# A change to a kernel

A Trainium2 kernel in raw Bass. Each change is traced through the code before it is run; then its result is given, and at the end why.

## The inputs

From the reference program:

~~~python
kernel_name = 'mk_xattn_seq_d2_seqx_r4_8b08bb'
~~~

The reference program's inputs, by name, type and shape:

~~~text
x: float32 [8, 112, 512]
ctx_2048: float32 [8, 375, 512]
mask_BxS2_bf1: bool [8, 375]
L0_xattn_ln1_w: float32 [512]
L0_xattn_ln1_b: float32 [512]
L0_xattn_q_w: float32 [512, 512]
L0_xattn_q_b: float32 [512]
L0_xattn_k_w: float32 [512, 512]
L0_xattn_k_b: float32 [512]
L0_xattn_v_w: float32 [512, 512]
L0_xattn_v_b: float32 [512]
L0_xattn_cproj_w: float32 [512, 512]
L0_xattn_cproj_b: float32 [512]
L0_xattn_ln2_w: float32 [512]
L0_xattn_ln2_b: float32 [512]
L0_xattn_fc_w: float32 [512, 2048]
L0_xattn_fc_b: float32 [2048]
L0_xattn_proj_w: float32 [2048, 512]
L0_xattn_proj_b: float32 [512]
L1_xattn_ln1_scale: float32 [512]
L1_xattn_ln1_offset: float32 [512]
L1_xattn_wq1: float32 [512, 2048]
L1_xattn_bq1: float32 [2048]
L1_xattn_wk1: float32 [512, 2048]
L1_xattn_bk1: float32 [2048]
L1_xattn_wv1: float32 [512, 2048]
L1_xattn_bv1: float32 [2048]
L1_xattn_wo1: float32 [2048, 512]
L1_xattn_bo1: float32 [512]
L1_xattn_bias_k1: float32 [1, 1, 16, 128]
L1_xattn_bias_v1: float32 [1, 1, 16, 128]
L1_xattn_ln2_scale: float32 [512]
L1_xattn_ln2_offset: float32 [512]
L1_xattn_wq2: float32 [512, 2048]
L1_xattn_bq2: float32 [2048]
L1_xattn_wk2: float32 [512, 2048]
L1_xattn_bk2: float32 [2048]
L1_xattn_wv2: float32 [512, 2048]
L1_xattn_bv2: float32 [2048]
L1_xattn_wo2: float32 [2048, 512]
L1_xattn_bo2: float32 [512]
L1_xattn_bias_k2: float32 [1, 1, 16, 128]
L1_xattn_bias_v2: float32 [1, 1, 16, 128]
L1_xattn_ln_mlp_scale: float32 [512]
L1_xattn_ln_mlp_offset: float32 [512]
L1_xattn_w_fc1: float32 [512, 2048]
L1_xattn_b_fc1: float32 [2048]
L1_xattn_w_fc2: float32 [2048, 512]
L1_xattn_b_fc2: float32 [512]
~~~

## The kernel

This version passes the check below. Parts that the changes do not touch are left out, as marked.

~~~python
from contextlib import ExitStack
import concourse.bass as bass
from concourse import mybir
F32 = mybir.dt.float32
F32R = mybir.dt.float32r
U8 = mybir.dt.uint8
ACT = mybir.ActivationFunctionType
ALU = mybir.AluOpType
AX_X = mybir.AxisListType.X
ds = bass.ds
P = 128
NB = 8
LQ = 112
LK = 375
KW = LK + 1
D = 512
DT = D // P
ROWS = NB * LQ
RT = ROWS // P
HALF = ROWS // 2
KEY_TILES = [(0, 128), (128, 128), (256, LK - 256)]
GROUPS = 4
PAIRS = NB // 2
QUADS = NB // 4
NT = 4
SUB0 = 4
HD0, HD1 = 32, 128
# ... lines 28 to 34 left out
C_BQ0, C_BK0, C_BV0, C_FC0, C_FC1, C_LN = 0, 4, 8, 12, 28, 44
N_CA = C_LN + 8 * 5
# ... lines 37 to 44 left out
SQUARE = 32
BANDS = 4
BAND = LQ // BANDS
BLOCKS = 12
FIRST_PIECES, LATE_PIECES = range(6), {1: (6,), 3: (7,)}
LAST_PIECE_PARTS = {2: (0, 2), 3: (2, DT)}
CHUNK_MAX = 512
# ... lines 52 to 57 left out
        self.layer, self.sub = layer, sub
        self.tile0, self.unit0, self.batch0 = tile0, unit0, batch0
# ... lines 60 to 77 left out
class Place:
    def __init__(self, att, a, group, pair, parity, final=False):
        self.att, self.a, self.group, self.pair, self.parity = att, a, group, pair, parity
        self.b = 2 * pair + parity
        self.swap = isinstance(self.b, int) and self.b == NB - 1
        self.final_pair = final
        self.final = final and self.swap
        self.head = all(isinstance(i, int) and i == 0 for i in (group, pair))
        blocks = a * GROUPS + group
        self.batch = att.batch0 + blocks * NB + self.b
        self.same_parity = att.batch0 // 2 + blocks * PAIRS + pair
        self.block = blocks
        self.tile = self.batch * NT
        self.unit = att.units_before(self.tile)
        self.loads = isinstance(self.b, int) and self.b == att.loading and (group > 0 or not att.layer and not self.head)
# ... lines 93 to 98 left out
        self.block_b = B_V0 if att.layer == 0 else B_L1 + 2 + PER_LAYER * a + group
    def next(self):
        if self.swap:
            return Place(self.att, self.a, self.group + 1, 0, 0)
        if self.parity:
            return Place(self.att, self.a, self.group, self.pair + 1, 0, self.final_pair)
        return Place(self.att, self.a, self.group, self.pair, 1, self.final_pair)
    def before(self):
        if self.parity:
            return Place(self.att, self.a, self.group, self.pair, 0, self.final_pair)
        if self.head:
            return None
        if isinstance(self.pair, int) and self.pair == 0:
            return Place(self.att, self.a, self.group - 1, PAIRS - 1, 1)
        return Place(self.att, self.a, self.group, self.pair - 1, 1)
    def key(self, t):
        if t < NT:
            return self, t
        return None if self.final else (self.next(), t - NT)
    def after(self, batches):
        if batches == 0:
            return self
        return None if self.final else self.next().after(batches - 1)
# ... lines 122 to 134 stand in the diff
    eng.wait_ge(sem, value)
def build(nc, x_in, ctx_in, kd_in_all, mask_in, blocks_a, blocks_b, vec_a, vec_b, value_rows, value_bias_rows, row_bias, eye, out):
    q_scr = nc.dram_tensor("q_scratch", [GROUPS, NT, P, NB * P], F32).ap()
    o_scr = nc.dram_tensor("o_scratch", [GROUPS, NB, P, NT * LQ], F32).ap()
    ctx_scr = nc.dram_tensor("context", [NB, P, DT * KW], F32).ap()
    kd_scr = nc.dram_tensor("context_by_key_halves", [NB, DT, P, 2 * 3 * P], F32).ap()
    turned_scr = nc.dram_tensor("turned_probabilities", [2, P, BLOCKS * P], F32).ap()
    pex_scr = nc.dram_tensor("extra_probability", [2 * GROUPS, NB, NT * P], F32).ap()
    with ExitStack() as ctx:
        def sb(name, shape, dt=F32):
            return ctx.enter_context(nc.sbuf_tensor(name, shape, dt))
        def sem(name):
            return ctx.enter_context(nc.semaphore(name))
        x = sb("x", [P, RT, D])
        ident = sb("ident", [P, P])
        col_a = sb("col_a", [P, N_CA])
        col_b = sb("col_b", [P, 2 * N_CB1])
        xk = [sb(f"xk_{s}", [P, 32], F32R) for s in ("hi", "lo")]
        bias_row = sb("bias_row", [P, D])
        with ExitStack() as first_use:
            def passing(name, shape, dt=F32):
# ... lines 156 to 174 stand in the diff
        w = [[sb(f"w_{s}_{h}", [P, DT, D], F32R) for h in ("hi", "lo")] for s in "ab"]
        cs = [[sb(f"cs{i}_{h}", [P, 3 * CHUNK_MAX], F32R) for h in ("hi", "lo")] for i in range(2)]
        q_all = sb("q", [P, 4 * NT * P], F32R)
        q_by_layer = [[[q_all[:, (2 * i + h) * n:(2 * i + h + 1) * n] for h in range(2)] for i in range(2)]
                      for n in (NT * LQ, NT * P)]
        q = q_by_layer[0]
# ... lines 181 to 193 stand in the diff
        o = [o_all[:, D * i:D * (i + 1)] for i in range(2)]
        o_head = [o_all[:, HALF * i:HALF * (i + 1)].rearrange("p (b r) -> p b r", b=4) for i in range(2)]
# ... lines 196 to 199 left out
        max_neg, prob_sum, prob_rcp = (row_columns[:, 3 * RT + 4 * i:3 * RT + 4 * i + 4] for i in range(3))
# ... lines 201 to 203 left out
        ps_s = [bank(f"ps_s{i}") for i in range(2)]
        ps_t = [bank(f"ps_t{i}") for i in range(2)]
# ... lines 206 to 212 stand in the diff
        vec_t, vec_ev, vec_split, xv_diff = (sem(n) for n in ("vec_t", "vec_ev", "vec_split", "xv_diff"))
        cleared, warm = sem("cleared"), sem("warm")
        w_in = [sem(f"w_in_{s}") for s in "ab"]
# ... lines 216 to 220 left out
        q_mm, q_act, q_hi, q_lo = (sem("q_" + n) for n in ("mm", "act", "hi", "lo"))
        q_out = [sem(f"q_out{i}") for i in range(4)]
        q_in = [sem(f"q_in{i}") for i in range(2)]
        cs_hi, cs_lo = sem("cs_hi"), sem("cs_lo")
        k_mm, k_hi, k_lo, k_extra = sem("k_mm"), sem("k_hi"), sem("k_lo"), sem("k_extra")
        v_mm, v_ev = sem("v_mm"), sem("v_ev")
# ... lines 227 to 234 left out
        early_hi, early_lo = sem("early_hi"), sem("early_lo")
        extra_ev, extra_in, z_term, z_mm, z_ev = (
            sem(n) for n in ("extra_ev", "extra_in", "z_term", "z_mm", "z_ev"))
# ... lines 238 to 244 stand in the diff
        y_mm, x_add = sem("y_mm"), sem("x_add")
        h_mm, h_act, h_hi, h_lo = (sem("h_" + n) for n in ("mm", "act", "hi", "lo"))
        stored = sem("stored")
        act_waited, dve_waited, pool_waited, sp_waited = (sem(n + "_waited") for n in ("act", "dve", "pool", "sp"))
# ... lines 249 to 281 left out
        def pair_of(att, a, group, p, one_batch, final=False):
# ... lines 283 to 303 left out
        def fill(place, t, j):
            kind, *part = (FILL_FIRST if place.head and place.parity == 0 else FILL)[t][j]
            if kind == KEY:
# ... lines 307 to 318 stand in the diff
            last = place.before()
# ... lines 320 to 428 left out
        def _(sp):
            def load_block(slot, n, columns=range(NT)):
                if not exists(slot, n):
                    return
                src = (blocks_a, blocks_b)[slot][ds(n, 1)].rearrange("o p (k n) -> (o p) k n", k=DT)
                for t in columns:
                    wait(sp, w_lo[slot], 4 * (n - 1) + t + 1)
                    part = slice(t * P, (t + 1) * P)
                    sp.dma_start(w_raw[slot][:, :, part], src[:, :, part]).then_inc(w_in[slot], 16)
# ... lines 438 to 448 left out
            def load_context(place):
                wait(sp, cs_lo, DT * (place.batch - 1))
                sp.sem_inc(sp_waited, 1)
                sp.dma_start(ctx_raw[place.parity][:, 0:DT * KW],
                             ctx_in[ds(place.b, 1)].rearrange("o p f -> (o p) f")).then_inc(ctx_in_sem[place.parity], 16)
            def copy_context(b):
                sp.dma_start(ctx_scr[b], ctx_in[b]).then_inc(ctx_out, 16)
# ... lines 456 to 492 left out
            def load_q(place):
                wait(sp, s_mm, place.att.units_before(place.tile - NT))
                n = P if place.att.layer else LQ
                src = q_scr[place.group, :, :, place.b * n:(place.b + 1) * n].rearrange("t p r -> p t r")
                dst = q_by_layer[place.att.layer][place.parity][1].bitcast(F32).rearrange("p (t r) -> p t r", t=NT)
                sp.dma_start(dst, src).then_inc(q_in[place.parity], 16)
            def attend_first():
                def prologue(place):
# ... lines 501 to 516 stand in the diff
                    sp.wait_ge(z_out[i], 16 * 2 * QUADS * (GROUPS * a + group + 1))
# ... lines 518 to 668 left out
        def _(pool):
# ... lines 670 to 695 left out
            def context_lo(place):
                pool.wait_ge(cs_hi, place.batch + 1)
                for c in range(DT):
# ... lines 699 to 715 stand in the diff
                    col = 16 * place.a + NT * place.group + t
                    wait(pool, s_mm, ATT1.units_before(place.tile + t - 1))
# ... lines 718 to 720 left out
                def turned_lo(place):
                    pool.wait_ge(t_hi, turned_batches(place) + 1)
                    for j in range(3):
# ... lines 724 to 744 stand in the diff
                def epilogue(place):
                    split_lo(1, place.block_b + 1)
# ... lines 747 to 764 left out
        def _(act):
# ... lines 766 to 774 left out
            def deviation(e, r):
                act.wait_ge(ln_agg, RT * e + r + 1)
                if isinstance(e, int) and (e, r) == (0, 0):
                    act.wait_ge(warm, 1)
                act.sem_inc(act_waited, 1)
                act.activation(std[:, r:r + 1], mean_var[:, r, 1:2], ACT.Sqrt, bias=eps_column[:, 0:1]).then_inc(ln_std, 1)
# ... lines 781 to 843 left out
            def value_out(place, i):
# ... lines 845 to 847 left out
                act.activation(v[place.parity][0:n, i, :], ps_v[0:n, :], ACT.Identity).then_inc(v_ev, 1)
            def split_q(place):
# ... lines 850 to 855 stand in the diff
                    act.wait_ge(k_mm, tile + 1)
                    wait(act, s_mm, ATT0.units_before(tile - 1))
# ... lines 858 to 876 stand in the diff
                    key_hi(place, 1)
                    for j in range(SUB0):
# ... lines 879 to 885 left out
                def tile(place, t):
# ... lines 887 to 889 left out
                        value_finished(place, t, 0)
# ... lines 891 to 903 stand in the diff
                    split_hi(1, place.block_b + 1, [s], lambda s: (v_mm, 3 * place.batch + 3))
                def mlp_part(place, s):
                    split_hi(0, place.block_a + 1, [s], lambda s: (k_mm, place.tile + NT))
                def final_tile(place, t):
# ... lines 908 to 916 left out
                    if t < 2:
# ... lines 918 to 939 stand in the diff
                        if place.final:
# ... lines 941 to 947 stand in the diff
# ... lines 948 to 1058 left out
            def project(layer, a, group, slot, n, step, x0, norm=None):
# ... lines 1060 to 1063 left out
                if layer == 0:
# ... lines 1065 to 1070 stand in the diff
                    scaled(norm, 4)
# ... lines 1072 to 1125 left out
        def _(dve):
# ... lines 1127 to 1145 left out
            def reciprocal_deviation(e, r):
                dve.wait_ge(ln_std, RT * e + r + 1)
                dve.reciprocal(rstd[:, r:r + 1], std[:, r:r + 1]).then_inc(ln_rstd, 1)
# ... lines 1149 to 1159 stand in the diff
                z = o[r % 2].rearrange("p (k n) -> p k n", k=DT)
# ... lines 1161 to 1226 left out
            def context_hi(place):
                dve.wait_ge(ctx_in_sem[place.parity], 16 * place.same_parity + 16)
                dve.tensor_copy(cs[place.parity][0][:, 0:DT * KW], ctx_raw[place.parity][:, 0:DT * KW]).then_inc(cs_hi, 1)
# ... lines 1230 to 1238 left out
            def split_q(place):
# ... lines 1240 to 1245 stand in the diff
                dve.wait_ge(s_rcp, unit + 1)
                before()
                dve.tensor_scalar(p[rows, 0:LK], p[rows, 0:LK],
                                  prob_rcp[rows, col:col + 1], None, ALU.mult).then_inc(s_norm, 1)
            def attend_first():
# ... lines 1251 to 1258 left out
                def masked_maximum(place, t, j):
                    unit = place.unit + SUB0 * t + j
# ... lines 1261 to 1279 stand in the diff
                    split_lo(0, A_M0, [2])
# ... lines 1281 to 1287 left out
                def prologue(place):
# ... lines 1289 to 1291 left out
                    key_lo(place, 1)
# ... lines 1293 to 1302 stand in the diff
                        for j in range(SUB0):
                            if following:
# ... lines 1305 to 1312 stand in the diff
                                split_lo(1, place.block_b + 1, [PROJECTION_LOW[t, j]])
                            if place.final and (t, j) == (2, 1):
# ... lines 1315 to 1338 stand in the diff
                    dve.wait_ge(k_hi, place.tile + t + 1)
# ... lines 1340 to 1346 left out
                def normalized_1(place, t):
                    buf, col = t % 2, NT * place.parity + t
                    def extra_probability():
                        if t == 0 and not place.head:
                            dve.wait_ge(extra_out[place.parity], 16 * place.pairs)
                        dve.tensor_scalar(extra_p[:, col:col + 1], prob[buf][:, LK:KW], prob_rcp[:, buf:buf + 1], None,
                                          ALU.mult).then_inc(extra_ev, 1)
                    normalize(place.unit + t, prob[buf], buf, extra_probability, slice(0, P))
                    if place.final:
                        return
                    dve.wait_ge(s_norm, place.unit + t + 1)
                    if t == 0:
                        wait(dve, blocks_out, 16 * (turned_batches(place) - (place.head and place.parity)))
                    dve.transpose(image(place).rearrange("p (s j t e) -> p t j s e", s=4, j=3, t=NT)[:, t],
                                  prob[buf][:, 0:BLOCKS * SQUARE].rearrange("p (j s e) -> p j s e", j=3, s=4)).then_inc(block_turn, 1)
# ... lines 1362 to 1458 left out
            def project(layer, a, group, slot, n, step, x0, norm=None):
                if layer == 0:
# ... lines 1461 to 1465 left out
                    scale(3)
# ... lines 1467 to 1473 stand in the diff
                    measure(norm, 5)
# ... lines 1475 to 1492 left out
            def mlp(m, fg, e, x0, norm=None, before=None):
# ... lines 1494 to 1534 left out
                if norm is not None:
# ... lines 1536 to 1543 stand in the diff
        def _(pe):
# ... lines 1545 to 1549 left out
            def turn_row(e, r):
                pe.wait_ge(ln_xhat, RT * e + r + 1)
                wait(pe, ln_act, RT * e + r - 1)
                if isinstance(e, int) and e == 0:
                    pe.wait_ge(vec_ev, 4)
                for c in range(DT):
                    last = pe.transpose(ps_t[r % 2][:, c * P:(c + 1) * P], row_place(e, r)[:, c * P:(c + 1) * P], ident[:])
                last.then_inc(ln_turn, 1)
            def ln(e, x0):
# ... lines 1559 to 1599 left out
            def key(place, t, part=(0, DT)):
                if part[0] == 0:
                    if t == 0:
                        context_ready(place)
                    pe.wait_ge(w_lo[0], 4 * place.block_a + t + 1)
                    if two_key_banks(place, t) and not place.att.layer:
                        pe.wait_ge(q_act, 7)
                    wait(pe, k_lo, place.tile + t - (1 if two_key_banks(place, t) else 0))
                for c in range(*part):
                    if t == 0 and place.att.layer:
                        pe.wait_ge(cs_lo, DT * place.batch + c + 1)
                    last = product(key_bank(place, t)[:, 0:KW],
                                   [w[0][s][:, c, t * P:(t + 1) * P] for s in range(2)],
                                   [cs[place.parity][s][:, c * KW:(c + 1) * KW] for s in range(2)],
                                   c == 0, c == DT - 1)
                if part[1] == DT:
                    last.then_inc(k_mm, 1)
# ... lines 1617 to 1629 left out
            def first_row(r, part=(0, NT)):
                if part[0] == 0:
# ... lines 1632 to 1638 stand in the diff
                        pe.wait_ge(s_max, SUB0 * NT * NB)
                    else:
                        pe.wait_ge(x_add, r - 1)
                for t in range(*part):
                    last = product(first_row_bank(r)[:], [act_t[s][:, t, r * P:(r + 1) * P] for s in range(2)],
# ... lines 1644 to 1650 stand in the diff
                        pe.wait_ge(q_lo, place.batch + 1)
                    wait(pe, s_max, place.unit + SUB0 * t)
                    for i, (q_s, k_s) in enumerate(((0, 0), (0, 1), (1, 0))):
                        for j in range(SUB0):
                            rows = slice(HD0 * j, HD0 * (j + 1))
                            last = pe.matmul(ps_s0[j][0:LQ, 0:KW], q[place.parity][q_s][rows, t * LQ:(t + 1) * LQ],
# ... lines 1657 to 1683 stand in the diff
                    key(place, 1)
# ... lines 1685 to 1687 left out
                def one_batch(place):
                    for t in range(NT):
                        if place.key(t + 1):
# ... lines 1691 to 1698 stand in the diff
                            if kind == VALUE:
                                value(*part)
# ... lines 1701 to 1707 stand in the diff
                    unit, buf = place.unit + t, t % 2
                    pe.wait_ge(k_lo, place.tile + t + 1)
                    pe.wait_ge(k_extra, place.tile + t + 1 - ATT1.tile0)
                    wait(pe, s_exp, unit - 1)
                    product(ps_s[buf][:, 0:KW], [q_by_layer[1][place.parity][s][:, t * P:(t + 1) * P] for s in range(2)],
                            [k[buf][s][:] for s in range(2)], True, True).then_inc(s_mm, 1)
                def last_turned(place, t):
                    pe.wait_ge(s_norm, place.unit + t + 1)
                    if t == 3:
                        pe.wait_ge(last_lo, NT * a + 1)
                    for j, (k0, n) in enumerate(KEY_TILES):
                        last = pe.transpose(last_bank(t)[0:n, j * P:(j + 1) * P], prob[t % 2][:, k0:k0 + n], ident[:])
                    last.then_inc(last_turn, 1)
# ... lines 1721 to 1792 left out
            def project(layer, a, group, slot, n, step, x0, norm=None):
                if layer == 0:
# ... lines 1795 to 1800 stand in the diff
                    turn_row(norm, 4)
# ... lines 1802 to 1860 left out
        rows, columns = weight.shape
# ... lines 1862 to 1904 left out
~~~

## The check

Each version is built for the chip and then run in the instruction-level simulator with its race detector on. The run must end, and the outputs must be finite and agree with the reference within bounds. A version can fail by a data race, a semaphore race, a deadlock, NaN or inf, wrong values, a read of memory that it has not written, or a refusal by the build. The simulator fills memory that was never written with NaN and refuses most reads of bytes that still belong to an earlier tile.

## Change 1, to the kernel above

~~~diff
--- before.py
+++ after.py
@@ -122,13 +122,15 @@
     def split_column(self, t):
         return self.att.split_slots.get((self.b, t)) if isinstance(self.b, int) else None
     def split_own(self, t):
-        return {2: (0, 1), 3: (2, 3)}.get(t, ()) if self.att.layer and self.loads else ()
+        slots = {(2, 1): (0,), (2, 2): (1,), (3, 1): (2,), (3, 2): (3,)}
+        return slots.get((self.b, t), ()) if self.att.layer and self.group > 0 else ()
     def column(self, kind, t):
         if self.att.layer == 0:
             return kind[0] + t
         return N_CB1 * self.a + kind[1] + NT * self.group + t
 ATT0 = Attention(0, SUB0, 0, 0, 0)
 ATT1 = Attention(1, 1, NB * NT, NB * NT * SUB0, NB)
+LAST_0 = Place(ATT0, 0, 0, PAIRS - 1, 1, True)
 def wait(eng, sem, value):
     if isinstance(value, int) and value <= 0:
         return
@@ -156,19 +158,19 @@
                 return first_use.enter_context(nc.sbuf_tensor(name, shape, dt))
             act_t_hi = passing("act_t_hi", [P, DT, ROWS], F32R)
             v = [passing(f"v{i}", [P, 3, D]) for i in range(2)]
-            prob_2 = passing("prob2", [P, LK])
+            prob_2 = passing("prob2", [P, 3 * P])
         sums_hi = sb("sums_hi", [P, DT, 4 * HALF], F32R)
         with ExitStack() as first_use:
             act_t_lo = passing("act_t_lo", [P, DT, ROWS], F32R)
             ctx_raw = [passing(f"ctx_raw{i}", [P, 3 * D]) for i in range(2)]
-            prob_3 = passing("prob3", [P, LK])
+            prob_3 = passing("prob3", [P, 3 * P])
         sums_lo = sb("sums_lo", [P, DT, 4 * HALF], F32R)
         act_t, sums = [act_t_hi, act_t_lo], [sums_hi, sums_lo]
         with ExitStack() as first_use:
-            shared = passing("shared", [P, SUB0 * 3 * LQ])
+            shared = passing("shared", [P, BLOCKS * P])
             mask_u8 = passing("mask_u8", [LQ, NB * LK], U8)
             key_add = passing("key_add", [LQ, LK])
-        extra = sb("extra", [P, 4 * NT * P + HALF])
+        extra = sb("extra", [P, 4 * NT * P + HALF + 168])
         extra_b = extra[:, 0:4 * NT * P].rearrange("p (g e t) -> p t g e", e=SQUARE, t=NT)
         term = extra[:, 4 * NT * P:4 * NT * P + HALF]
         w_raw = [sb(f"w_raw_{s}", [P, DT, D]) for s in "ab"]
@@ -181,13 +183,14 @@
         k = [[sb(f"k{i}_{h}", [P, KW], F32R) for h in ("hi", "lo")] for i in range(2)]
         prob = [sb(f"prob{i}", [P, D]) for i in range(2)]
         prob_0 = [*prob, prob_2, prob_3]
-        prob_t = [shared[:, 3 * LQ * i:3 * LQ * (i + 1)] for i in range(SUB0)]
         xhat = [shared[:, D * i:D * (i + 1)] for i in range(2)]
         ckd = sb("ckd", [P, DT, 2 * 3 * P], F32R)
         early = [t[:, 0:DT * EARLY_ROWS].rearrange("p (t r) -> p t r", t=DT) for t in (cs[1][1], q_all)]
         pt = [[sb(f"pt{i}_{h}", [P, 3 * D], F32R) for h in ("hi", "lo")] for i in range(2)]
         blocks = sb("blocks", [P, BLOCKS * P])
-        prob_1 = [blocks[:, 3 * P * j:3 * P * (j + 1)] for j in range(SUB0)]
+        images_0 = [shared[:], blocks[:]]
+        rcp_rows = sb("rcp_rows", [P, P])
+        o_rows = [sb(f"o_rows{i}", [P, LQ]) for i in range(2)]
         extra_p = sb("extra_p", [P, 2 * NT])
         extra_delta = sb("extra_delta", [P, 32])
         o_all = sb("o", [P, 2 * D])
@@ -206,7 +209,7 @@
         ps_o = [bank(f"ps_o{i}") for i in range(2)]
         ps_y = [ps_k, ps_v, *ps_o]
         ps_c = [ps_v, ps_o[1]]
-        ps_s0, ps_t0, ps_o0 = [*ps_s, ps_t[1], ps_o[1]], ps_t[0], ps_o[0]
+        ps_s0, ps_o0 = [*ps_s, ps_t[1], ps_o[1]], ps_o[0]
         vecs_in, mask_in_sem = sem("vecs_in"), sem("mask_in")
         x_in_sem = [sem(f"x_in{i}") for i in range(2)]
         ctx_in_sem = [sem(f"ctx_in{i}") for i in range(2)]
@@ -238,7 +241,9 @@
         z_out = [sem(f"z_out{i}") for i in range(2)]
         s_mm, s_max, s_exp, s_rcp, s_norm = (sem("s_" + n) for n in ("mm", "max", "exp", "rcp", "norm"))
         key_masked = sem("key_masked")
-        t_mm, t_ev, av_mm = sem("t_mm"), sem("t_ev"), sem("av_mm")
+        sq_turn, sq_out, rcp_wide, rcp_mm, rcp_ev, o_norm, av_mm = (
+            sem(n) for n in ("sq_turn", "sq_out", "rcp_wide", "rcp_mm", "rcp_ev", "o_norm", "av_mm"))
+        sq_in = [sem(f"sq_in{i}") for i in range(2)]
         o_ev, o_lo = sem("o_ev"), sem("o_lo")
         p_in = [sem(f"p_in{i}") for i in range(len(OUT_CHUNKS))]
         p_hi, p_lo = sem("p_hi"), sem("p_lo")
@@ -307,12 +312,17 @@
                 tile = place.key(t + 2)
                 return (KEY, (*tile, part)) if tile else (None, None)
             return (None, None) if place.final else (VALUE, (place.next(), *part))
-        def turn_bank(j):
-            return ps_s0[j - 1] if j else ps_t0
-        def prob_place(t, j):
-            return (prob_0, prob_1)[t % 2][j]
         def first_row_bank(r):
             return ps_o[1] if r == RT - 1 else (ps_v, ps_k)[r % 2]
+        def tile_before(place, t):
+            if t:
+                return place, t - 1
+            last = place.before()
+            return (last, NT - 1) if last else None
+        def turned_0(tile):
+            return pt[tile % 2][1][:].bitcast(F32).rearrange("p (i j h e) -> p j h i e", i=BANDS, j=3, h=SUB0)
+        def rcp_bank():
+            return ps_o0[:, P:P + LQ]
         def row_place(e, r):
             return prob[r][:, 0:D] if isinstance(e, int) and e == 1 and r < 2 else xhat[r % 2]
         def chunks(place, t):
@@ -501,16 +511,36 @@
                     for i in range(4):
                         sp.wait_ge(q_out[i], 32)
                     sp.sem_inc(sp_waited, 1)
+                    store_squares(0)
+                def store_squares(tile):
+                    sp.wait_ge(sq_turn, SUB0 * (tile + 1))
+                    wait(sp, sq_in[tile % 2], 64 * (tile // 2))
+                    sp.sem_inc(sp_waited, 1)
+                    sp.dma_start(turned_scr[tile % 2], images_0[tile % 2]).then_inc(sq_out, 16)
+                def load_squares(tile):
+                    sp.wait_ge(sq_out, 16 * (tile + 1))
+                    wait(sp, av_mm, tile - 1)
+                    sp.sem_inc(sp_waited, 1)
+                    src = turned_scr[tile % 2].rearrange("(i a) (s f) -> s a i f", i=BANDS, s=4)
+                    for s in range(4):
+                        rows = slice(SQUARE * s, SQUARE * (s + 1))
+                        dst = pt[tile % 2][1][rows, :].bitcast(F32).rearrange("a (i f) -> a i f", i=BANDS)
+                        sp.dma_start(dst, src[s]).then_inc(sq_in[tile % 2], 16)
                 def one_batch(place):
-                    if not place.final:
-                        load_q(place.next())
-                    copy_context(place.b)
-                    if place.after(2):
-                        load_context(place.after(2))
-                    if isinstance(place.b, int) and place.b == 0:
-                        load_block(1, 1)
-                    if place.swap:
-                        load_block(1, place.block_b + 2)
+                    for t in range(NT):
+                        load_squares(place.tile + t)
+                        if t == 0 and not place.final:
+                            load_q(place.next())
+                        if t == 1:
+                            copy_context(place.b)
+                        if t == 0 and place.after(2):
+                            load_context(place.after(2))
+                        if t == 2 and isinstance(place.b, int) and place.b == 0:
+                            load_block(1, 1)
+                        if t == 2 and place.swap:
+                            load_block(1, place.block_b + 2)
+                        if place.key(t + 1):
+                            store_squares(place.tile + t + 1)
                 batches_first(sp, prologue, one_batch)
             def land(group, a, part=range(len(OUT_CHUNKS))):
                 for i in range(2):
@@ -699,17 +729,23 @@
                     part = slice(c * KW, (c + 1) * KW)
                     pool.tensor_tensor(cs[place.parity][1][:, part], ctx_raw[place.parity][:, part],
                                        cs[place.parity][0][:, part], ALU.subtract).then_inc(cs_lo, 1)
-            def whole_lo(place, chunks):
+            def whole_lo(place):
                 pool.wait_ge(cs_hi, place.batch + 1)
                 hi, lo = cs[place.parity]
-                for c in chunks:
+                for c in range(DT):
                     part = slice(c * KW, (c + 1) * KW)
                     pool.tensor_tensor(lo[:, part], lo[:, part].bitcast(F32), hi[:, part], ALU.subtract).then_inc(cs_lo, 1)
             def attend_first():
                 def one_batch(place):
                     for t in range(NT):
-                        if t == 2 and place.after(2):
+                        if t == 1 and not place.final:
+                            split_q_lo(place.next())
+                        if t == 3 and place.after(2):
                             context_lo(place.after(2))
+                def split_q_lo(place):
+                    pool.wait_ge(q_hi, place.batch + 1)
+                    hi, lo = q_by_layer[0][place.parity]
+                    pool.tensor_tensor(lo, lo.bitcast(F32), hi, ALU.subtract).then_inc(q_lo, 1)
                 batches_first(pool, skip, one_batch)
             def attend(a):
                 def extra_key(place, t):
@@ -724,21 +760,19 @@
                         hi, lo = (key_tile(s, place, j) for s in range(2))
                         pool.tensor_tensor(lo, lo.bitcast(F32), hi, ALU.subtract).then_inc(t_lo, 1)
                 def prologue(place):
-                    whole_lo(place, range(DT))
-                    whole_lo(place.next(), range(DT))
+                    whole_lo(place)
+                    whole_lo(place.next())
                     for t in range(ATT1.key_ahead):
                         extra_key(place, t)
                 def one_batch(place):
                     for t in range(NT):
+                        if t == 3 and place.after(2):
+                            whole_lo(place.after(2))
                         tile = place.key(t + ATT1.key_ahead)
                         if tile:
                             extra_key(*tile)
-                        if t == 0 and place.before() and place.after(1):
-                            whole_lo(place.after(1), (2, 3))
                         if t == 1 and place.before():
                             turned_lo(place.before())
-                        if t == 3 and place.after(2):
-                            whole_lo(place.after(2), (0, 1))
                         if place.split_column(t) is not None:
                             split_lo(0, place.block_a + 1, [place.split_column(t)])
                         split_lo(1, place.block_b, place.split_own(t))
@@ -850,6 +884,10 @@
                 act.wait_ge(q_in[place.parity], 16 * place.same_parity + 16)
                 halves = q_by_layer[place.att.layer][place.parity]
                 act.activation(halves[0], halves[1].bitcast(F32), ACT.Identity).then_inc(q_hi, 1)
+            def output_hi(place, t):
+                act.wait_ge(o_norm, place.tile + t + 1)
+                act.activation(act_t[0][:, t, ds(place.b * LQ, LQ)], o_rows[t % 2][:], ACT.Identity,
+                               bias=col_a[:, C_BV0 + t:C_BV0 + t + 1]).then_inc(o_ev, 1)
             def attend_first():
                 def key_hi(place, t):
                     tile = place.tile + t
@@ -858,19 +896,20 @@
                     act.sem_inc(act_waited, 1)
                     act.activation(k[t % 2][0][:], key_bank(place, t)[:, 0:KW], ACT.Identity,
                                    bias=col_a[:, C_BK0 + t:C_BK0 + t + 1]).then_inc(k_hi, 1)
-                def turned(place, t, j):
-                    act.wait_ge(t_mm, place.unit + SUB0 * t + j + 1)
-                    wait(act, av_mm, place.tile + t)
-                    act.activation(prob_t[j][:], turn_bank(j)[:, 0:3 * LQ], ACT.Identity).then_inc(t_ev, 1)
                 def exp(place, t, j):
                     act.wait_ge(s_max, place.unit + SUB0 * t + j + 1)
-                    act.activation(prob_place(t, j)[0:LQ, 0:LK], prob_place(t, j)[0:LQ, 0:LK], ACT.Exp,
+                    act.activation(prob_0[j][0:LQ, 0:LK], prob_0[j][0:LQ, 0:LK], ACT.Exp,
                                    bias=max_neg[0:LQ, j:j + 1], scale=-1.0,
                                    accum_out=prob_sum[0:LQ, j:j + 1]).then_inc(s_exp, 1)
-                def output_hi(place, t):
-                    act.wait_ge(av_mm, place.tile + t + 1)
-                    act.activation(act_t[0][:, t, ds(place.b * LQ, LQ)], ps_o0[:, 0:LQ], ACT.Identity,
-                                   bias=col_a[:, C_BV0 + t:C_BV0 + t + 1]).then_inc(o_ev, 1)
+                def rcp_out(place, t):
+                    act.wait_ge(rcp_mm, place.tile + t + 1)
+                    wait(act, o_lo, place.tile + t - 1)
+                    act.activation(o_rows[t % 2][:], rcp_bank(), ACT.Identity).then_inc(rcp_ev, 1)
+                def context_hi(place):
+                    act.wait_ge(ctx_in_sem[place.parity], 16 * place.same_parity + 16)
+                    act.wait_ge(k_mm, place.tile - NT)
+                    act.activation(cs[place.parity][0][:, 0:DT * KW], ctx_raw[place.parity][:, 0:DT * KW],
+                                   ACT.Identity).then_inc(cs_hi, 1)
                 def prologue(place):
                     split_q(place)
                     key_hi(place, 0)
@@ -891,13 +930,10 @@
                     exp(*following, 1)
                     if t != 2:
                         key_hi(*place.key(t + 2))
-                    turned(place, t, 0)
-                    turned(place, t, 1)
                     exp(*following, 2)
-                    turned(place, t, 2)
-                    turned(place, t, 3)
                     if t == 2:
                         key_hi(*place.key(t + 2))
+                    rcp_out(place, t)
                     exp(*following, 3)
                     value_finished(place, t, 3)
                 def projection_part(place, s):
@@ -918,22 +954,17 @@
                         key_hi(*place.key(t + 2))
                     if t >= 2:
                         mlp_part(place, 2 * t - 4)
-                    turned(place, t, 0)
-                    turned(place, t, 1)
+                    rcp_out(place, t)
                     if t < 3:
                         exp(*following, 2)
-                    if t == 3:
-                        deviation(1, 0)
-                        deviation(1, 1)
-                    turned(place, t, 2)
-                    turned(place, t, 3)
-                    if t < 3:
                         exp(*following, 3)
                     if t == 0:
                         projection_part(place, 1)
                     if t == 2:
                         mlp_part(place, 1)
                     if t == 3:
+                        deviation(1, 0)
+                        deviation(1, 1)
                         deviation(1, 2)
                 def one_batch(place):
                     for t in range(NT):
@@ -941,7 +972,10 @@
                             final_tile(place, t)
                         else:
                             tile(place, t)
-                        output_hi(place, t)
+                        if tile_before(place, t):
+                            output_hi(*tile_before(place, t))
+                        if t == 2 and place.after(2):
+                            context_hi(place.after(2))
                         if place.split_column(t) is not None and not place.final:
                             split_hi(0, place.block_a + 1, [place.split_column(t)],
                                      lambda s: (k_mm, place.tile + NT * (1 - place.parity) + s + 1))
@@ -1065,6 +1099,7 @@
                     deviation(norm, 3)
                     scaled(norm, 0)
                     scaled(norm, 1)
+                    output_hi(LAST_0, NT - 1)
                     scaled(norm, 2)
                     deviation(norm, 4)
                     scaled(norm, 3)
@@ -1149,11 +1184,8 @@
             def normalized(e, r):
                 dve.wait_ge(ln_rstd, RT * e + r + 1)
                 wait(dve, ln_turn, RT * e + r - 1)
-                if isinstance(e, int) and e == 1:
-                    if r < 2:
-                        dve.wait_ge(t_mm, SUB0 * (NT * NB - 1))
-                    else:
-                        dve.wait_ge(av_mm, NT * NB)
+                if isinstance(e, int) and e == 1 and r >= 2:
+                    dve.wait_ge(sq_out, 16 * (NT * NB - 1))
                 dve.tensor_scalar(row_place(e, r), x[:, r, :], mean_var[:, r, 0:1], rstd[:, r:r + 1],
                                   ALU.subtract, ALU.mult).then_inc(ln_xhat, 1)
             def halves(e, r):
@@ -1240,6 +1272,17 @@
                 dve.wait_ge(q_hi, place.batch + 1)
                 hi, lo = q_by_layer[place.att.layer][place.parity]
                 dve.tensor_tensor(lo, lo.bitcast(F32), hi, ALU.subtract).then_inc(q_lo, 1)
+            def normalized_0(place, t):
+                tile = place.tile + t
+                dve.wait_ge(av_mm, tile + 1)
+                dve.wait_ge(rcp_ev, tile + 1)
+                dve.tensor_tensor(o_rows[t % 2][:], ps_o0[:, 0:LQ], o_rows[t % 2][:], ALU.mult).then_inc(o_norm, 1)
+            def output_lo(place, t):
+                rows = ds(place.b * LQ, LQ)
+                dve.wait_ge(o_ev, place.tile + t + 1)
+                dve.scalar_tensor_tensor(out=act_t[1][:, t, rows], in0=o_rows[t % 2][:],
+                                         scalar=col_a[:, C_BV0 + t:C_BV0 + t + 1], in1=act_t[0][:, t, rows],
+                                         op0=ALU.add, op1=ALU.subtract).then_inc(o_lo, 1)
             def normalize(unit, p, col, before=skip, rows=slice(0, LQ)):
                 dve.wait_ge(s_exp, unit + 1)
                 dve.reciprocal(prob_rcp[rows, col:col + 1], prob_sum[rows, col:col + 1]).then_inc(s_rcp, 1)
@@ -1261,19 +1304,22 @@
                     if (t, j) == (0, 0):
                         mask_keys(place)
                     dve.wait_ge(s_mm, unit + 1)
-                    wait(dve, t_mm, unit - 2 * SUB0 + 1)
                     dve.sem_inc(dve_waited, 1)
-                    dve.tensor_tensor_reduce(out=prob_place(t, j)[0:LQ, 0:LK], in0=ps_s0[j][0:LQ, 0:LK], in1=key_add[:],
+                    dve.tensor_tensor_reduce(out=prob_0[j][0:LQ, 0:LK], in0=ps_s0[j][0:LQ, 0:LK], in1=key_add[:],
                                              scale=-1.0, scalar=LARGEST, op0=ALU.add, op1=ALU.min,
                                              accum_out=max_neg[0:LQ, j:j + 1]).then_inc(s_max, 1)
-                def normalized_0(place, t, j):
-                    normalize(place.unit + SUB0 * t + j, prob_place(t, j), j)
-                def output_lo(place, t):
-                    rows = ds(place.b * LQ, LQ)
-                    dve.wait_ge(o_ev, place.tile + t + 1)
-                    dve.scalar_tensor_tensor(out=act_t[1][:, t, rows], in0=ps_o0[:, 0:LQ],
-                                             scalar=col_a[:, C_BV0 + t:C_BV0 + t + 1], in1=act_t[0][:, t, rows],
-                                             op0=ALU.add, op1=ALU.subtract).then_inc(o_lo, 1)
+                def squares_0(place, t, j):
+                    tile = place.tile + t
+                    dve.wait_ge(s_exp, place.unit + SUB0 * t + j + 1)
+                    if j == 0:
+                        wait(dve, sq_out, 16 * (tile - 1))
+                    dve.transpose(images_0[tile % 2].rearrange("p (s j h e) -> p h j s e", s=4, j=3, h=SUB0)[:, j],
+                                  prob_0[j][:, 0:3 * P].rearrange("p (j s e) -> p j s e", j=3, s=4)).then_inc(sq_turn, 1)
+                def widened(place, t):
+                    tile = place.tile + t
+                    wait(dve, rcp_mm, tile)
+                    dve.reciprocal(rcp_rows[0:LQ, :].rearrange("p (h e) -> p h e", h=SUB0),
+                                   prob_sum[0:LQ, :].unsqueeze(2).broadcast_to([LQ, SUB0, HD0])).then_inc(rcp_wide, 1)
                 def first_rows():
                     for r in (0, 1):
                         measure(1, r)
@@ -1293,10 +1339,15 @@
                     dve.wait_ge(mask_in_sem, 16)
                     for i in range(2):
                         dve.wait_ge(q_out[i], 32)
+                    for t in prob_0:
+                        last = dve.memset(t[:, 0:3 * P], 0.0)
+                    last.then_inc(cleared, 1)
+                    dve.wait_ge(cleared, 3)
                     for j in range(SUB0):
                         masked_maximum(place, 0, j)
                     for j in range(SUB0):
-                        normalized_0(place, 0, j)
+                        squares_0(place, 0, j)
+                    widened(place, 0)
                 def one_batch(place):
                     for t in range(NT):
                         following = place.key(t + 1)
@@ -1305,8 +1356,11 @@
                                 masked_maximum(*following, j)
                                 if j == 3 and place.key(t + 2) and (place.final or t == 2):
                                     key_lo(*place.key(t + 2))
+                            if j == 0 and place.tile + t >= 2:
+                                output_lo(*tile_before(*tile_before(place, t)))
+                            if following:
                                 if j:
-                                    normalized_0(*following, j - 1)
+                                    squares_0(*following, j - 1)
                                 if j == 2 and not place.final and t != 2:
                                     key_lo(*place.key(t + 2))
                             if place.final and (t, j) in PROJECTION_LOW:
@@ -1315,24 +1369,23 @@
                                 split_lo(0, place.block_a + 1, [0])
                             if place.final and (t, j) == (2, 0):
                                 add_y(0, 0, 0)
-                            if (t, j) == (2, 0) and place.after(2):
-                                wait(dve, k_mm, place.after(2).tile - NT)
-                                context_hi(place.after(2))
                         if place.final and t == 2:
                             add_y(1, 0, 0)
                         if following:
-                            normalized_0(*following, SUB0 - 1)
+                            squares_0(*following, SUB0 - 1)
+                            widened(*following)
                         if place.final and t == 0:
                             split_lo(1, place.block_b + 1, [1])
                         if place.final and t == 2:
                             split_lo(0, place.block_a + 1, [1])
                         if place.final and t == 3:
                             first_rows()
-                        output_lo(place, t)
+                        if tile_before(place, t):
+                            normalized_0(*tile_before(place, t))
                         if place.split_column(t) is not None and not place.final:
                             split_lo(0, place.block_a + 1, [place.split_column(t)])
-                        if t == 1 and not place.final:
-                            split_q(place.next())
+                        if place.final and t == 3:
+                            output_lo(*tile_before(place, t))
                 batches_first(dve, prologue, one_batch)
             def attend(a):
                 def key_lo(place, t):
@@ -1467,7 +1520,9 @@
                     halves(norm, 0)
                     measure(norm, 4)
                     halves(norm, 1)
+                    normalized_0(LAST_0, NT - 1)
                     scale(4)
+                    output_lo(LAST_0, NT - 1)
                     halves(norm, 2)
                     halves(norm, 3)
                     add_y(5, 0, 0)
@@ -1536,8 +1591,8 @@
                     halves(norm, 4)
                     norm_tail(norm, (5,))
             dve.memset(eps_column[:, 0:1], EPS).then_inc(cleared, 1)
-            for bank in (*ps_s, *ps_t):
-                last = dve.memset(bank[:], 0.0)
+            for i in range(2):
+                last = dve.memset(ps_t[i][:], 0.0)
             last.then_inc(cleared, 1)
             schedule(dve, ln, contexts, query, attend_first, attend, project, mlp)
         @block.tensor
@@ -1632,7 +1687,7 @@
                     pe.wait_ge(w_lo[1], 4 * B_O0 + 4)
                     pe.wait_ge(o_lo, NT * -(-(r + 1) * P // LQ))
                     if r == 0:
-                        pe.wait_ge(t_ev, SUB0 * NT * (NB - 1) + SUB0)
+                        pe.wait_ge(v_ev, 3 * NB)
                     elif r == 1:
                         pe.wait_ge(k_lo, NT * NB)
                     elif r == RT - 1:
@@ -1644,7 +1699,25 @@
                                    [w[1][s][:, t, :] for s in range(2)], t == 0, t == NT - 1)
                 if part[1] == NT:
                     last.then_inc(y_mm, 1)
+            def weighted(place, t):
+                tile = place.tile + t
+                wait(pe, o_norm, tile)
+                if t == 0:
+                    pe.wait_ge(v_ev, 3 * place.batch + 3)
+                pe.wait_ge(sq_in[tile % 2], 64 * (tile // 2 + 1))
+                for i, n in enumerate(n for _, n in KEY_TILES):
+                    for j in range(SUB0):
+                        rows = slice(HD0 * j, HD0 * (j + 1))
+                        last = pe.matmul(ps_o0[rows, 0:P], v[place.parity][0:n, i, t * P + rows.start:t * P + rows.stop],
+                                         turned_0(tile)[0:n, i, j], start=(i == 0), stop=(i == 2))
+                last.then_inc(av_mm, 1)
             def attend_first():
+                def reciprocals(place, t):
+                    tile = place.tile + t
+                    pe.wait_ge(rcp_wide, tile + 1)
+                    wait(pe, rcp_ev, tile)
+                    wait(pe, o_norm, tile - 1)
+                    pe.transpose(rcp_bank(), rcp_rows[0:LQ, :], ident[0:LQ, 0:LQ]).then_inc(rcp_mm, 1)
                 def score_quad(place, t):
                     pe.wait_ge(k_lo, place.tile + t + 1)
                     if t == 0:
@@ -1657,27 +1730,6 @@
                                              k[t % 2][k_s][rows, :], start=(i == 0), stop=(i == 2))
                             if i == 2:
                                 last.then_inc(s_mm, 1)
-                def turn(place, t, j):
-                    unit = place.unit + SUB0 * t + j
-                    pe.wait_ge(s_norm, unit + 1)
-                    if j and place.key(t + 1):
-                        pe.wait_ge(s_max, unit + SUB0)
-                    for i, n in enumerate(n for _, n in KEY_TILES):
-                        last = pe.transpose(turn_bank(j)[0:n, i * LQ:(i + 1) * LQ],
-                                            prob_place(t, j)[0:LQ, i * P:i * P + n], ident[0:LQ, 0:LQ])
-                    last.then_inc(t_mm, 1)
-                def weighted(place, t):
-                    if t == 0:
-                        pe.wait_ge(v_ev, 3 * place.batch + 3)
-                    wait(pe, o_lo, place.tile + t)
-                    pe.wait_ge(t_ev, place.unit + SUB0 * (t + 1))
-                    for i, n in enumerate(n for _, n in KEY_TILES):
-                        for j in range(SUB0):
-                            rows = slice(HD0 * j, HD0 * (j + 1))
-                            last = pe.matmul(ps_o0[rows, 0:LQ],
-                                             v[place.parity][0:n, i, t * P + rows.start:t * P + rows.stop],
-                                             prob_t[j][0:n, i * LQ:(i + 1) * LQ], start=(i == 0), stop=(i == 2))
-                    last.then_inc(av_mm, 1)
                 def prologue(place):
                     pe.wait_ge(q_act, 8 - 2)
                     key(place, 0)
@@ -1691,8 +1743,7 @@
                             score_quad(*place.key(t + 1))
                         for j in range(SUB0):
                             if j == 2:
-                                for turned in range(SUB0):
-                                    turn(place, t, turned)
+                                reciprocals(place, t)
                             kind, part = fill(place, t, j)
                             if kind == KEY:
                                 key(*part)
@@ -1701,7 +1752,8 @@
                             if place.final and (t, j) in ROWS_FIRST:
                                 r, half = ROWS_FIRST[t, j]
                                 first_row(r, (half, half + 2))
-                        weighted(place, t)
+                        if tile_before(place, t):
+                            weighted(*tile_before(place, t))
                 batches_first(pe, prologue, one_batch)
             def attend(a):
                 def scores(place, t):
@@ -1795,6 +1847,7 @@
                     turn_row(norm, 0)
                     turn_row(norm, 1)
                     first_row(5)
+                    weighted(LAST_0, NT - 1)
                     turn_row(norm, 2)
                     turn_row(norm, 3)
                     first_row(6)
~~~

### Trace

1. Hunks in order.
- `split_own`, `LAST_0`: Pool split slots moved; name for the last layer-0 batch.
- Allocation: `prob_2`/`prob_3` to 384 columns, `shared` to 1536, `extra` +168, new `rcp_rows`, `o_rows`, `images_0`; `prob_t`, `prob_1` gone.
- Banks: `ps_t0` gone; `rcp_bank()` is columns 128:240 of `ps_o0`.
- Semaphores: `t_mm`, `t_ev` replaced by `sq_turn`, `sq_out`, `sq_in`, `rcp_*`, `o_norm`.
- SP: `store_squares`, `load_squares` through `turned_scr` and `pt[..][1]`.
- Pool: layer-0 `split_q_lo`, `whole_lo` over four chunks.
- ACT: `output_hi`, `rcp_out`, `context_hi`; `turned` gone.
- DVE: unnormalized transposes, `widened`, `normalized_0`, `output_lo`; layer 0 no longer calls `normalize`; memset narrowed to `ps_t`.
- PE: `weighted` one tile late, `reciprocals`; `turn` gone; a `first_row` wait changed.

2. Overlays. `act_t_hi` 14336, two `v` 12288, `prob_2` 1536 give 28160 bytes, under the 28672 of `sums_hi`. The second group has the same sum. The third is 6144 + 3000 + 1500 = 10644, or 10656 if each is padded to 32 bytes; `extra` is (2048+448+168)*4 = 10656. It covers its group. The whole total cannot be formed; new tensors add 512 + 896 bytes.

3. Is the turned layout right? `squares_0` writes image[32i+e, s, j, h, a] from head h, query 32i+a, key 128j+32s+e. The load places it at partition 32s+e, column (i, j, h, a). `turned_0(tile)[0:n, i, j]` then selects key tile and head and gives 4*32 = 128 query columns. The product is 32 output rows by 128 columns, as `ps_o0[rows, 0:P]` states. Rows 112..127 and columns 375..383 of `prob_0` come from the new memset, whose `cleared` count reaches 1+1+1 = 3. They hold zeros.

4. SP counts. Tile 0: `sq_turn` >= 4, store, `sq_out` 16; load waits 16 and raises `sq_in[0]` to 64; `weighted` waits 64. Tile 1 store follows that load's issue. Tile 2 store waits `sq_in[0]` >= 64; tile 31 waits 64*15 on `sq_in[1]`. Each load first waits for its own store's full count, so two stores are not in flight on `sq_out`. The next load of one parity waits `av_mm` >= tile-1, by which the earlier `sq_in` count was consumed. These counts hold.

5. Does the layer-0 output chain block itself? At tile T: PE `reciprocals(T)` wants `rcp_ev` >= T and `o_norm` >= T-1; ACT `rcp_out(T)` wants `o_lo` >= T-1, produced by DVE's `output_lo(T-2)` at j = 0, which wants `o_ev` >= T-1 from ACT's previous iteration. DVE ends with `normalized_0(T-1)`, wanting `av_mm` >= T. Trips 0, 1 and 15 progress. At T = 31, `output_lo(30)` waits for `output_hi(30)`, issued after deviations fed by `first_rows`, which DVE has already issued. Tile 31 finishes in `project` through `LAST_0`. Row 6 needs `o_lo` >= 32 and is issued after `weighted(LAST_0)`. No cycle appears in the printed lines.

6. Is the shared bank safe? `reciprocals(T)` waits for earlier readers of both column ranges. `weighted(T-1)` comes later on PE and waits `o_norm` >= T-1, `v_ev` and `sq_in`, but not `rcp_ev` >= T+1. ACT's `rcp_out(T)` reads columns 128:240 of that bank after `rcp_mm`. The Trainium skill's PSUM page says a TensorE write and a ScalarE read of one bank and quadrant collide even at disjoint columns. At T = 1, `weighted(0)` may overlap `rcp_out(1)`; `sq_in[0]` does not depend on it. The byte ranges are disjoint, and overlap depends on timing, so this is a possible conflict. It stays open.

7. Are `o_rows` and `prob_sum` reused too early? `rcp_out(T)` waits until `output_lo(T-2)` is done. `widened` follows `squares_0(..., 3)`, which waits for the last of four exps; the next exp needs an `s_max` issued after `widened`. These close.

8. Context moves. ACT `context_hi` waits `k_mm` at `place.after(2).tile - NT`, so the current batch's keys are complete; Pool's subtraction waits `cs_hi`. `whole_lo` still adds four per batch. Each query low half has one `q_lo` increment: Pool's in layer 0 for batches 1 to 7, at t = 1.

9. Removed work: which increments went with it? The old layer 0 called `normalize` per head, which does `.then_inc(s_rcp, 1)` on the reciprocal and `.then_inc(s_norm, 1)` on the scaling. That was 8 batches * 4 tiles * 4 heads = 128 of each. The new `squares_0` increments only `sq_turn`; `widened` increments only `rcp_wide`; `normalized_0` only `o_norm`. Layer 0 now leaves `s_rcp` = `s_norm` = 0.

10. Do later waits still count those 128? `ATT1 = Attention(1, 1, NB * NT, NB * NT * SUB0, NB)` is unchanged and sets `unit0` to 128. The body of `units_before` is left out, but the printed uses fix its scale: layer 1 calls `normalize(place.unit + t, ...)`, whose first line is `dve.wait_ge(s_exp, unit + 1)`, and `s_exp` still gets 128 layer-0 increments. The same `unit` is used for `s_rcp`.

11. First layer-1 tile: unit = 128. `s_exp` reaches 129 and passes. The reciprocal raises `s_rcp` from 0 to 1. Next is `dve.wait_ge(s_rcp, unit + 1)`, a wait for 129. Every further `s_rcp` increment is a later instruction on this same DVE queue. It never passes. `extra_probability`, the normalization and `block_turn` are never reached; PE and SP later starve on them. No hunk adds 128 to `s_rcp` or lowers the argument, and the printed code has no other incrementer.

12. Ranking. The `s_rcp` stall is met on every schedule once layer 1 begins. The bank overlap of step 6 is earlier in time but only possible, and depends on how ACT's small read falls against PE. The expectation is that layer 0 completes and the run then stops in DVE's first layer-1 `normalize`.

Verdict before the run: it deadlocks (chance of passing: 3 in 100).

### Result

The version failed with a data race.

~~~text
RaceCondition: Single-core race (core 0)
WRITE(prob0) without proper synchronization with prior op READ(prob0) which is DVE instruction #88, but this WRITE is only synchronized with DVE instructions through #87.
Prior Instruction I-10776 : DVE StreamTranspose wait:S[s_exp]>=1 out=[dt.float32@shared_set:[[1536, 128], [128, 3], [384, 4], [1, 32]]] in=[dt.float32@prob0_set:[[512, 128], [1, 384]]]  update:S[sq_turn]++1
Current Instruction I-10786 : DVE TENSOR_TENSOR_REDUCE_ADD_MIN out=[dt.float32@prob0_set:[[512, 112], [1, 375]], dt.float32@row_columns_set+21:[[33, 112], [1, 1]]] in=[dt.float32@ps_s0_set:[[512, 112], [1, 375]], dt.float32@key_add_set:[[375, 112], [1, 375]], 340282346638528860000000000000000000000, -1] isa_opcode=174 verify=True op_name=TENSOR_TENSOR_REDUCE_ADD_MIN rd1_en=True subdim=0 shape=CustomDveShape.TTSS imm2=0.0 row=1 perf_max=0 stateful=False 
~~~

## Trying a fix

The message has DVE's transpose of tile 0, head 0 (`s_exp` >= 1) reading `prob0` as instruction #88, and tile 1's `tensor_tensor_reduce` rewriting it while ordered only through #87. The change put all tiles in `prob_0` and removed `masked_maximum`'s `t_mm` wait, so nothing orders tile 1's head 0 write after tile 0's `squares_0`. Steps 3 and 7 missed this reuse. For global unit u, the previous tile's transpose makes count u - SUB0 + 1. The one wait covers all four heads. Steps 9 to 11 show a second fault: layer 1 expects 128 layer-0 counts in `s_rcp` and `s_norm`. Counting the transposes in `s_norm` instead of `sq_turn` supplies its 128 and the needed order; a `sem_inc` per head restores `s_rcp`, including for any left-out waits on either.

~~~diff
--- before.py
+++ after.py
@@ -242,6 +242,6 @@
         s_mm, s_max, s_exp, s_rcp, s_norm = (sem("s_" + n) for n in ("mm", "max", "exp", "rcp", "norm"))
         key_masked = sem("key_masked")
-        sq_turn, sq_out, rcp_wide, rcp_mm, rcp_ev, o_norm, av_mm = (
-            sem(n) for n in ("sq_turn", "sq_out", "rcp_wide", "rcp_mm", "rcp_ev", "o_norm", "av_mm"))
+        sq_out, rcp_wide, rcp_mm, rcp_ev, o_norm, av_mm = (
+            sem(n) for n in ("sq_out", "rcp_wide", "rcp_mm", "rcp_ev", "o_norm", "av_mm"))
         sq_in = [sem(f"sq_in{i}") for i in range(2)]
         o_ev, o_lo = sem("o_ev"), sem("o_lo")
@@ -514,5 +514,5 @@
                     store_squares(0)
                 def store_squares(tile):
-                    sp.wait_ge(sq_turn, SUB0 * (tile + 1))
+                    sp.wait_ge(s_norm, SUB0 * (tile + 1))
                     wait(sp, sq_in[tile % 2], 64 * (tile // 2))
                     sp.sem_inc(sp_waited, 1)
@@ -1305,4 +1305,5 @@
                         mask_keys(place)
                     dve.wait_ge(s_mm, unit + 1)
+                    wait(dve, s_norm, unit - SUB0 + 1)
                     dve.sem_inc(dve_waited, 1)
                     dve.tensor_tensor_reduce(out=prob_0[j][0:LQ, 0:LK], in0=ps_s0[j][0:LQ, 0:LK], in1=key_add[:],
@@ -1315,5 +1316,6 @@
                         wait(dve, sq_out, 16 * (tile - 1))
                     dve.transpose(images_0[tile % 2].rearrange("p (s j h e) -> p h j s e", s=4, j=3, h=SUB0)[:, j],
-                                  prob_0[j][:, 0:3 * P].rearrange("p (j s e) -> p j s e", j=3, s=4)).then_inc(sq_turn, 1)
+                                  prob_0[j][:, 0:3 * P].rearrange("p (j s e) -> p j s e", j=3, s=4)).then_inc(s_norm, 1)
+                    dve.sem_inc(s_rcp, 1)
                 def widened(place, t):
                     tile = place.tile + t
~~~

Tile 1, head 0 now waits for count 1, and every later head for the transpose four units earlier; each such transpose is already issued, so the wait cannot block itself. Layer 1 enters with 128 in both counters, and no memory is added. The risks are the separate `s_rcp` increment meeting the semaphore checker, another unordered reuse behind the first fault, and the shared-bank overlap of step 6. These leave the outcome moderately likely to pass. Chance of passing: 62 in 100.

The patched version failed with a data race.

~~~text
PsumBankConflict: PSUM bank conflict (core 0): Activation READ(ps_o0) and the earlier PE WRITE(ps_o0) both use PSUM bank 6, partitions 0-31, and nothing orders them: the earlier instruction is PE instruction #282 and engine Activation is only synchronized with PE instructions through #267. Two engines may not access one 2048-byte PSUM bank within the same 32-partition quadrant at the same time, reads included and whether or not their bytes overlap (here partitions 0-31 on PE and 0-127 on Activation): the bank is one single-ported RAM per partition and the hardware does not arbitrate. On trn2 the NEFF runs to completion and NRT reports TRAINIUM_NC_ERROR_TYPE_PSUM_COLLISION (NRT_EXEC_COMPLETED_WITH_ERR, code 1004), a colliding read can return corrupted data and a colliding Activation or DVE write is mostly dropped; measured for every pairing of a PE write, an Activation read or write and a DVE read or write in one block, clean across quadrants and across banks. Order the two with a semaphore wait, or put them on different banks. (neuron-cc's scheduler fences such pairs, in a pass conco
~~~

### A second try, on top of the first

The `prob0` race is gone; the new message is a second fault that it hid, the overlap left open in step 6. ACT's read of `ps_o0`, likely `rcp_out`, is ordered through PE #267, likely the transpose raising `rcp_mm`; the earlier PE write is #282, likely in `weighted` on head 0's partitions 0-31. In trip T, `reciprocals(T)` precedes `rcp_out(T)`, while `weighted(T-1)` waits for `o_norm`, `v_ev` and `sq_in`, never that read. `weighted` for `tile` = T-1 must wait for `rcp_ev` >= T+1, that is `tile + 2`; for tile 31, in `project`, the total is only 32, hence the cap. This also parts `rcp_out(T)` from `normalized_0(T-1)`, which waits for `av_mm`. The opposite direction is covered by `reciprocals`: `rcp_ev` >= T and `o_norm` >= T-1. The message is cut after these facts.

~~~diff
--- before.py
+++ after.py
@@ -1704,4 +1704,5 @@
             def weighted(place, t):
                 tile = place.tile + t
+                pe.wait_ge(rcp_ev, min(tile + 2, NT * NB))
                 wait(pe, o_norm, tile)
                 if t == 0:
~~~

Every access of `ps_o0` by PE, ACT and DVE in the printed layer-0 lines is now ordered. `rcp_out(T)` needs `rcp_mm` from earlier in the same PE trip and `o_lo` >= T-1, which rests on `weighted(T-2)`, so no cycle appears; the cap serves tile 31. Remaining risks are left-out lines that reuse the bank while `project` finishes tile 31, and the restored `s_rcp` count, which layer 1 has yet to test. Chance of passing: 66 in 100.

The patched version passed the check.

The run confirms that the `prob0` write and the `ps_o0` bank are now ordered, and layer 1 ends with the restored counts; the patched version was not run on a chip. The patch cures both faults. `weighted` can no longer overlap the next tile's `rcp_out`, which the two may not do while they share the bank. No run tested the `s_rcp` and `s_norm` edits alone, and their use for left-out waits was a guess.

## Why change 1 failed

Before the change, a second buffer set and PE as last reader, covered by `t_mm`, protected `prob_0`. The deciding rule, that DVE queue order alone does not order this pair, comes from the first message. The Trainium skill's PSUM page calls the queue strict FIFO, and its VectorE page measures a missing-semaphore hazard for a read after a write, which one intervening DVE op removes. This pair is a write after a read, and several DVE ops stand between, so harm on a chip is unlikely; for this pair the added wait mainly gives the checker the order that it asks for.

The second fault follows the PSUM page's rule that a TensorE write and a ScalarE read may not meet in one bank and quadrant, even at disjoint columns. Before the change, no ACT read stood beside a `weighted` write in that bank: `output_hi` waited for `av_mm`, and the next `weighted` for `o_lo`. This one is a real hazard on a chip.

The trace in hindsight. Step 9's count is right, but its question was too narrow. It asked only "which increments went with it?" and never listed the removed waits, among them `wait(dve, t_mm, unit - 2 * SUB0 + 1)`. Step 7 tested reuse of `o_rows` and `prob_sum` but not of `prob_0`. Step 1 names `prob_1` as gone, and no step followed that up. Asking which wait covers the `squares_0` read before the next `masked_maximum` would have shown that, in the printed layer-0 lines, `sq_turn` is awaited only by SP, in `store_squares`.

Step 6 found the bank overlap, quoted the right rule and named the missing wait, yet left it open as a matter of timing. The checker asks for an order, not for a likely schedule, so that step already held a failure. Step 12 then ranked a layer-1 stall first and expected layer 0 to complete, although both reported faults lie in layer 0; the verdict of a deadlock was wrong.

Steps 9 to 11 found a further fault by the arithmetic. No run shows it: the first failing run stopped earlier, and both patched versions restore the missing 128 in `s_rcp` and in `s_norm`. Step 11 did not name the layer-1 waits on `s_norm`, such as `dve.wait_ge(s_norm, place.unit + t + 1)`, which count the same 128.

To carry over. When a change moves the last reader of a buffer to the engine that next overwrites it, list the deleted waits and find a semaphore that covers the new read; this race detector does not accept DVE queue order for it. When a change puts a second value into a PSUM bank, order every two accesses by different engines that share a 32-partition quadrant of the bank, not only those on the same columns.
